# A change to a kernel

A Trainium2 kernel in raw Bass. Each change is traced through the code before it is run; then its result is given, and at the end why.

## The inputs

The reference program's inputs, by name, type and shape:

~~~text
x: float32 [2, 64, 1024]
ctx_4096: float32 [2, 1024, 1024]
L0_xattn_x1_scale: float32 [1]
L0_xattn_x1_zp: float32 [1]
L0_xattn_x2_scale: float32 [1]
L0_xattn_x2_zp: float32 [1]
L0_attn_wq: float32 [1024, 1024]
L0_attn_bq: float32 [1024]
L0_attn_wk: float32 [1024, 256]
L0_attn_bk: float32 [256]
L0_attn_wv: float32 [1024, 256]
L0_attn_bv: float32 [256]
L0_ffn_A: float32 [64, 16, 1024]
L0_ffn_B: float32 [64, 1024, 16]
L0_ffn_Wr: float32 [64, 1024]
L1_xattn_affine_w: float32 [16]
L1_xattn_affine_b: float32 [1]
L1_attn_Wq: float32 [1024, 1024]
L1_attn_Wk: float32 [1024, 256]
L1_attn_Wv: float32 [1024, 256]
L1_attn_Wo: float32 [1024, 1024]
L1_ffn_route_w: float32 [8, 1024]
L1_ffn_A: float32 [8, 16, 1024]
L1_ffn_Bw: float32 [8, 1024, 16]
~~~

## The kernel

This version passes the check below. Parts that the changes do not touch are left out, as marked.

~~~python
from contextlib import ExitStack
import numpy as np
import concourse.bass as bass
from concourse import mybir
F32 = mybir.dt.float32
BF16 = mybir.dt.bfloat16
U32 = mybir.dt.uint32
ALU = mybir.AluOpType
ACT = mybir.ActivationFunctionType
AX = mybir.AxisListType
P = 128
NB = 2
S = 64
D = 1024
KT = D // P
HALF = 512
H, KV, DH = 32, 8, 32
DKV = KV * DH
NPTS = 1024
# ... lines 20 to 24 left out
EXPERTS, RANK = 64, 16
# ... lines 26 to 44 left out
C_ID, C_COS, C_SIN, C_MASK, C_IOTA, C_PCOL, C_SELJ, C_SELK = 0, 128, 160, 192, 256, 264, 265, 273
C_ALL = 289
def shape_constants():
# ... lines 48 to 53 left out
    c[:, C_COS:C_COS + DH] = np.tile(np.cos(ang), (1, 2))
# ... lines 55 to 64 left out
def build(nc, A, out):
    with ExitStack() as ctx:
        sems = {}
        def sem(name):
            if name not in sems:
                sems[name] = ctx.enter_context(nc.semaphore(name))
            return sems[name]
        def sb(name, shape, dt=F32):
            return ctx.enter_context(nc.sbuf_tensor(name, shape, dt))
# ... lines 74 to 78 left out
        xn = sb("xn", [P, D])
        xnT = sb("xnT", [P, D])
        bufX = sb("bufX", [P, 2048])
        bufY = sb("bufY", [P, 2048])
        bufZ = sb("bufZ", [P, 1280])
# ... lines 84 to 95 left out
        smx = sb("smx", [P, H])
        sden = sb("sden", [P, H])
# ... lines 98 to 101 left out
        rt = sb("rt", [P, 6 * EXPERTS])
        tbl = bufZ[:, 0:192].rearrange("p (t c) -> p t c", t=3)
        tpart = sb("tpart", [P, 3, 64], BF16)
        wsel = sb("wsel", [P, 32])
        meanT = sb("meanT", [P, P])
        turn = sb("turn", [P, 2 * DH])
# ... lines 108 to 113 stand in the diff
        h1 = sb("h1", [P, EXP1 + P])
        rsq = sb("rsq", [P, 1])
        onesr = bufY[0:1, 1536:1536 + P]
        scale_row = bufY[0:1, 1536 + P:1540 + P]
        xout = bufX[:, 0:D]
        wsum = bufY[:, 0:3 * HALF]
        ident = cst[:, C_ID:C_ID + P]
        cosb = cst[:, C_COS:C_COS + DH]
        sinb = cst[:, C_SIN:C_SIN + DH]
        maskb = cst[:, C_MASK:C_MASK + S]
# ... lines 124 to 128 left out
        r1, r2, d1, d2, ss = (sc2[:, i:i + 1] for i in range(5))
        banks = ctx.enter_context(nc.psum_tensor("banks", [P, 4 * NPTS], F32))
        pair = [banks[:, NPTS * i:NPTS * (i + 1)] for i in range(4)]
        def dist_of(t):
            return pair[2 if t in (13, 15) else 0]
        bank = [pair[i // 2][:, (i % 2) * HALF:(i % 2 + 1) * HALF] for i in range(8)]
# ... lines 135 to 138 left out
        Wo = arc[:, :].rearrange("p (k n) -> p k n", k=KT)
# ... lines 140 to 142 left out
        Wkv1 = are[:, 8192:12288].rearrange("p (k n) -> p k n", k=KT)
        LOb = [are[:, 0:8192].bitcast(BF16), ring[:, :].bitcast(BF16)]
        a1raw = bufX[:, 0:D]
        b1raw = bufX[:, D:2 * D].rearrange("p (k i r) -> p k i r", k=EXP1, i=8)
        rwraw = bufY[0:EXP1, D:2 * D]
        wrraw = ard[0:EXPERTS, 0:1024]
        slot = [ring[:, 2048 * i:2048 * i + 2048] for i in range(4)]
        quant = bufZ[:, 0:1024].bitcast(U8).rearrange("p (i n) -> p i n", i=2)
        quant_x = bufZ[:, 1024:1280].bitcast(U8)
        def ctx_chunk(i):
            b, k, n = CHUNKS[i]
            return (ard if b else ring)[:, k * D:(k + n) * D]
        bias = bufY[0:1, 0:1536]
        c1T = xnT[:, :].bitcast(BF16).rearrange("p (k b m) -> p k b m", k=KT, b=NB)
        xnTk = xnT[:, :].rearrange("p (k m) -> p k m", k=KT)
        qT = bufZ[:, 0:1024].rearrange("p (c m) -> p c m", c=8)
# ... lines 159 to 164 stand in the diff
        def gathered(s0, s1, r):
            m = 2 * NN * (s1 - s0)
            o = NPTS * ((s0 + 2) % 4)
            return banks[:, o:o + m * 32].rearrange("p (m h r) -> p m h r", m=m, r=r)
        permuted = [(are if u < 4 else ring)[:, 1024 * (u % 4):1024 * (u % 4) + 1024] for u in range(8)] + [bperm[:, :]]
        def neighbours_of(s0, s1):
            p0 = GATHERED[s0]
            n4 = 2 * (p0 % 2)
            t = xnT[:, :].rearrange("p (j u b n k) -> p u b n k j", j=4, u=2, b=NB, n=4)
# ... lines 174 to 177 left out
        pts = bufX[:, 0:3 * w].rearrange("p (q m) -> p q m", q=3)
        left = bufX[:, 3 * w:6 * w].rearrange("p (q m) -> p q m", q=3)
        ptp = bufX[:, 6 * w:14 * w].bitcast(BF16)[:, 0:15 * w].rearrange("p (t q m) -> p t q m", t=5, q=3)
        feat = bufX[:, D:D + w * FEAT].rearrange("p (m f) -> p m f", m=w)
        FEAT_PAIR = (3, 1)
        w1T = knn_rows[:, 0:KT * (EXP1 + P)].rearrange("p (k n) -> p k n", k=KT)
        def layer_weights(l):
# ... lines 185 to 187 left out
            return (lambda k, h: Wq1[:, k, h * HALF:(h + 1) * HALF], lambda k: Wkv1[:, k, 0:DKV],
                    lambda k: Wkv1[:, k, DKV:2 * DKV])
        ctx_v = A["ctx_4096"].rearrange("b (k p) n -> b p k n", p=P)
# ... lines 191 to 194 left out
        def _(sp):
            def load(dst, src, name):
                sp.dma_start(dst, src).then_inc(sem(name), 16)
# ... lines 198 to 207 left out
            load(scal[:, 4:20], A["L1_xattn_affine_w"].partition_broadcast(P), "ld_affine")
            load(scal[:, 20:21], A["L1_xattn_affine_b"].partition_broadcast(P), "ld_affine")
            for n, (o, w) in (("L0_attn_wk", (D, DKV)), ("L0_attn_wq", (0, D)), ("L0_attn_wv", (D + DKV, DKV))):
                load(W0[:, :, o:o + w], A[n].rearrange("(k p) n -> p k n", p=P), "ld_" + n[-2:])
            sp.wait_ge(sem("ctx_quant"), 5)
            load(wrraw, A["L0_ffn_Wr"], "ld_wr")
            for i in range(4):
                load(slot[i].rearrange("p (c n) -> p c n", c=2),
                     A["L0_ffn_A"].rearrange("(c k) r d -> (k r) c d", c=KT)[:, 2 * i:2 * i + 2, :], f"ld_a{i}")
            for i in range(4):
                sp.wait_ge(sem("prep_filled"), 4 * i + 4)
                load(slot[i].rearrange("p (k n) -> p k n", k=16),
                     A["L0_ffn_B"].rearrange("k (p i) r -> p k (i r)", i=8)[:, 16 * i:16 * i + 16, :], f"ld_b{i}")
            sp.wait_ge(sem("qkv_done"), 1)
            load(Wkv1[:, :, 0:DKV], A["L1_attn_Wk"].rearrange("(k p) n -> p k n", p=P), "ld_wk")
            load(Wkv1[:, :, DKV:2 * DKV], A["L1_attn_Wv"].rearrange("(k p) n -> p k n", p=P), "ld_wv")
            sp.wait_ge(sem("stats_ready"), 3)
            load(a1raw, A["L1_ffn_A"].rearrange("e r d -> (e r) d"), "ld_f1")
            load(b1raw.rearrange("p k i r -> p k (i r)"), A["L1_ffn_Bw"].rearrange("k (p i) r -> p k (i r)", i=8), "ld_f1")
            load(rwraw, A["L1_ffn_route_w"], "ld_f1")
            def low_rows(i):
                t0, t1 = GROUPS[i]
                b, r = t0 // 8, slice((t0 % 8) * NN, (t0 % 8) * NN + (t1 - t0) * NN)
# ... lines 231 to 234 left out
                for q in range(t0 // 2, t1 // 2):
                    c = q % 4
                    load(LOb[b][:, 4096 * c:4096 * c + 4096],
                         lo_scratch[b, 32 * c:32 * c + 32, :].rearrange("p n -> (p n)").partition_broadcast(P), f"row_done{q}")
            low_rows(0)
            sp.wait_ge(sem("h0_filled"), 2)
            load(Wq1, A["L1_attn_Wq"].rearrange("(k p) n -> p k n", p=P), "ld_wq")
# ... lines 242 to 248 stand in the diff
            sp.wait_ge(sem("stored"), 32)
        @block.tensor
        def _(pe):
            mm, tp = nc.tensor.matmul, nc.tensor.transpose
            def dist(t):
                b, u, n4 = t // 8, (t // 4) % 2, t % 4
# ... lines 255 to 262 left out
                for h in range(2):
                    m = mm(dist_of(t)[:, h * HALF:(h + 1) * HALF], q, knn_R[b][:, h * HALF:(h + 1) * HALF], start=True, stop=True)
                m.then_inc(sem("dist_ready"), 1)
            def hold_clock(n, bk, low=0):
                for _ in range(n):
                    mm(bank[bk][low:P, 0:2 * P], idle_pat[:, low:P], idle_pat[:, :], start=True, stop=True)
            def transpose_points(b):
                for i in range(8):
                    m = tp(pair[FEAT_PAIR[b]][0:FEAT, i * P:(i + 1) * P], feat[:, 8 * b + i, :], ident)
                m.then_inc(sem(f"points{b}_filled"), 1)
            def transpose_x(n):
                for h in range(2):
                    pe.wait_ge(sem("xn_ready"), 2 * NORM_OF[n] + h + 1)
                    for k in range(4 * h, 4 * h + 4):
                        m = tp(bank[2 + h][:, (k % 4) * P:(k % 4 + 1) * P], xn[:, k * P:(k + 1) * P], ident)
                    m.then_inc(sem("xnT_filled"), 1)
            def prep(g, bk):
# ... lines 280 to 284 left out
                for q in range(4):
# ... lines 286 to 291 left out
                    m = tp(bank[bk][:, q * P:(q + 1) * P], src, ident)
# ... lines 293 to 297 left out
            def add_bias(g):
                k0, n = ((0, HALF), (HALF, HALF), (D, DKV), (D + DKV, DKV))[g]
                mm(qkv_out[g], onesr[:, :], bias[:, k0:k0 + n], start=True, stop=False)
            def transpose_low(i):
                t0, t1 = GROUPS[i]
                pe.wait_ge(sem("lo_ready"), i + 1)
                bk, o = LOW_AT[i]
# ... lines 305 to 371 stand in the diff
                pe.wait_ge(sem("xT_added"), EVEN_PICKS)
                project("kv", evens)
                pe.wait_ge(sem("xT_added"), len(PICKS))
                for h in range(2):
                    for k in range(4 * h, 4 * h + 4):
                        m = tp(bank[h][:, (k % 4) * P:(k % 4 + 1) * P], xnTk[:, k, :], ident)
                    m.then_inc(sem("mixed_filled"), 1)
                project("kv", odds)
                pe.wait_ge(sem("ld_wq"), 32)
                pe.wait_ge(sem("stats_ready"), 5)
                tp_mean = mv[:, 0:1].to_broadcast([P, P])
                mm(bank[6][:, 256:256 + P], tp_mean, ident, start=True, stop=True).then_inc(sem("mean_filled"), 1)
                project("q0", (0, 2))
# ... lines 385 to 435 stand in the diff
                    pe.wait_ge(sem(loaded), 16)
                    for k in range(KT):
                        if k in at:
                            dist(at[k])
                        m = mm(qkv_out[g], xnTk[:, k, :], w(k), start=False, stop=(k == KT - 1))
                    m.then_inc(sem(filled), 1)
                def queries_transposed(h):
                    pe.wait_ge(sem("rope_done"), 2 + h)
                    for c in range(4):
                        m = tp(bank[2 + h][:, c * P:(c + 1) * P], bufX[:, (4 * h + c) * P:(4 * h + c + 1) * P], ident)
                    m.then_inc(sem("qT_filled"), 1)
                def scores(r):
                    for a in range(2):
                        for j in range(4):
                            for b in range(NB):
                                m = mm(bank[2 + r][S * b:S * b + S, (4 * a + j) * S:(4 * a + j + 1) * S],
                                       qT[32 * r:32 * r + 32, 4 * a + j, S * b:S * b + S],
                                       kTt[32 * r:32 * r + 32, a, S * b:S * b + S], start=True, stop=True)
                    m.then_inc(sem("scores_filled"), 1)
                def probs_transposed(r):
                    pe.wait_ge(sem("probs_ready"), r + 1)
                    for c in range(4):
                        m = tp(bank[2 + r][:, c * P:(c + 1) * P], bufY[:, r * HALF + c * P:r * HALF + (c + 1) * P], ident)
                    m.then_inc(sem("PT_filled"), 1)
                def values(r):
                    pe.wait_ge(sem("PT_ready"), r + 1)
                    for c in range(4):
                        g = 4 * (c // 2) + r
                        o = (2 * g + c % 2) * DH
                        for dup in range(2):
                            for b in range(NB):
                                m = mm(bank[(2 if r // 2 else 6) + dup][S * b:S * b + S, o:o + DH],
                                       PT[S * dup:S * dup + S, r, c, S * b:S * b + S],
                                       vsb[S * dup:S * dup + S, b, g * DH:(g + 1) * DH], start=True, stop=True)
                    if r % 2:
                        m.then_inc(sem("attn_filled"), 1)
# ... lines 472 to 474 left out
                pe.wait_ge(sem("rope_done"), 1)
# ... lines 476 to 482 left out
                pe.wait_ge(sem("qkT_ready"), 3)
# ... lines 484 to 507 left out
            mm(bank[4][:, 0:4], onesr[:, :], scale_row, start=True, stop=True).then_inc(sem("scal_spread"), 1)
# ... lines 509 to 648 left out
            def add_x(h):
                mm(bank[4 + h][:, :], ident, x[:, h * HALF:(h + 1) * HALF], start=True, stop=False)
# ... lines 651 to 670 left out
            tp(bank[7][:, 0:P], xn[:, 0:P], ident).then_inc(sem("whT_filled"), 1)
# ... lines 672 to 676 left out
        def _(act):
            cp = nc.scalar.copy
# ... lines 679 to 684 left out
            def permute(u):
# ... lines 686 to 691 left out
                cp(permuted[u].rearrange("p (i k r) -> p i k r", i=8, k=8), src).then_inc(sem("perm_ready"), 1)
            def evac_prep(g, bk):
# ... lines 694 to 701 left out
                cp(dst, src).then_inc(sem("prep_evac"), 1)
            def first_attention():
                def evac_queries(h):
                    act.wait_ge(sem("qT_filled"), h + 1)
                    cp(bufZ[:, h * HALF:(h + 1) * HALF], bank[2 + h][:, :]).then_inc(sem("qkT_ready"), 1)
# ... lines 707 to 710 left out
                def evac_probs(r):
                    act.wait_ge(sem("PT_filled"), r + 1)
                    cp(bufX[:, r * HALF:(r + 1) * HALF], bank[2 + r][:, :]).then_inc(sem("PT_ready"), 1)
                act.wait_ge(sem("kT_filled"), 1)
                cp(bufZ[:, D:D + 2 * P], bank[6][:, 0:2 * P]).then_inc(sem("qkT_ready"), 1)
                evac_queries(0)
                act.wait_ge(sem("qkv_done"), 1)
                for b in range(NB):
                    for dup in range(2):
                        cp(vsb[S * dup:S * dup + S, b, :], bank[7][S * b:S * b + S, 0:DKV]).then_inc(sem("v_ready"), 1)
                evac_queries(1)
                act.wait_ge(sem("wrT_filled"), 1)
                cp(wrT[:, :, :].rearrange("p k e -> p (k e)"), bank[6][:, :]).then_inc(sem("wrT_ready"), 1)
# ... lines 724 to 738 left out
            def load(dst, src, name):
                act.dma_start(dst, src).then_inc(sem(name), 16)
# ... lines 741 to 757 left out
            nc.scalar.activation(quant_x, xn[:, :], ACT.Relu, bias=z1, scale=r1).then_inc(sem("x_quant"), 1)
# ... lines 759 to 761 left out
            for h in range(2):
                act.wait_ge(sem("xnT_filled"), h + 1)
                for b in range(NB):
                    src = bank[2 + h][:, :].rearrange("p (k m) -> p k m", k=4)[:, :, S * b:S * b + S]
                    cp(c1T[:, 4 * h:4 * h + 4, b, S * b:S * b + S], src).then_inc(sem("xnT_ready"), 1)
            for i in range(3, 7):
                scale_ctx(i)
            def column_sums(b):
                act.wait_ge(sem("xattn0_filled"), b + 1)
                o, s = S * b, S * (1 - b)
                for h in range(2):
                    nc.scalar.activation(bufX[o:o + S, h * HALF:(h + 1) * HALF], bank[4 + 2 * b + h][s:s + S, :],
                                         ACT.Copy, scale=sc2[s:s + S, 2:3]).then_inc(sem("colsum_ready"), 1)
# ... lines 775 to 780 left out
            def evac_stage(n):
                for h in range(2):
                    act.wait_ge(sem("xnT_filled"), 2 * n + h + 1)
                    cp(xnT[:, h * HALF:(h + 1) * HALF], bank[2 + h][:, :]).then_inc(sem("xnT_ready"), 1)
# ... lines 785 to 796 left out
            nc.scalar.activation(rt[:, 256:320], rt[:, 0:64], ACT.Exp, bias=rstd[:, 2:3]).then_inc(sem("route_exp"), 1)
# ... lines 798 to 806 left out
            for h in range(2):
                act.wait_ge(sem("hgT_filled"), h + 1)
                cp(xnT[:, h * HALF:(h + 1) * HALF], bank[2 + h][:, :]).then_inc(sem("hgT_ready"), 1)
# ... lines 810 to 814 left out
            for h in range(2):
                act.wait_ge(sem("f1_filled"), h + 1)
                cp(w1T[:, 4 * h:4 * h + 4, EXP1:EXP1 + P], bank[h][:, :].rearrange("p (k n) -> p k n", k=4))\
# ... lines 818 to 820 left out
            for h in range(2):
                act.wait_ge(sem("f1_filled"), h + 3)
                cp(BT1[:, h * HALF:(h + 1) * HALF], bank[h][:, :]).then_inc(sem("f1_evac"), 1)
            act.wait_ge(sem("f1_filled"), 5)
            cp(w1T[:, :, 0:EXP1], bank[0][:, 0:KT * EXP1].rearrange("p (k n) -> p k n", k=KT)).then_inc(sem("f1_evac"), 1)
            evac_stage(3)
            act.wait_ge(sem("mean_filled"), 1)
            nc.scalar.activation(meanT[:, :], bank[6][:, 256:256 + P], ACT.Copy, scale=-1.0).then_inc(sem("meanT_ready"), 1)
            act.wait_ge(sem("stats_ready"), 5)
# ... lines 830 to 869 stand in the diff
                act.wait_ge(sem("wo_filled"), h + 1)
                cp(x[:, h * HALF:(h + 1) * HALF], bank[4 + h][:, :]).then_inc(sem("new_x"), 1)
                act.wait_ge(sem("new_xT_filled"), h + 1)
                n = 256 if h else HALF
                cp(xnT[:, h * HALF:h * HALF + n], bank[2 + h][:, 0:n]).then_inc(sem("new_xT_ready"), 1)
            act.wait_ge(sem("whT_filled"), 1)
            cp(xnTk[:, 0, :], bank[7][:, 0:P]).then_inc(sem("whT_ready"), 1)
            act.wait_ge(sem("ffn1_filled"), 2)
            cp(xout[:, HALF:D], bank[5][:, :]).then_inc(sem("out1_ready"), 1)
        @block.vector
        def _(dve):
            v = nc.vector
            chain = [0]
            def link(ins):
                chain[0] += 1
                ins.then_inc(sem("dve_chain"), 1)
                dve.wait_ge(sem("dve_chain"), chain[0])
            def statistics(h, view=None):
                return v.bn_stats(stats[:, h, :], x[:, h * HALF:(h + 1) * HALF] if view is None else view)
            def aggregate(n, parts=2):
                v.bn_aggr(mv[:, :], stats[:, 0:parts, :]).then_inc(sem("stats_ready"), 1)
                dve.wait_ge(sem("stats_ready"), n + 1)
                v.tensor_scalar(negm[:, :], mv[:, 0:1], -1.0, None, ALU.mult).then_inc(sem("mean_ready"), 1)
            def normalise(n, meanwhile=None, parts=2):
# ... lines 894 to 897 left out
                for h in range(2):
                    c = slice(h * HALF, (h + 1) * HALF)
                    ins = v.tensor_scalar(xn[:, c], x[:, c], mv[:, 0:1], rstd[:, 0:1], ALU.subtract, ALU.mult)
                    ins.then_inc(sem("xn_ready" if n else "xn_normal"), 1)
                return ins
# ... lines 903 to 948 left out
            def rope(src, lo, g, cosb=cosb, sinb=sinb):
                hd, nr = DH // 2, src.shape[1] // (g * DH)
                ps = src.rearrange("p (r j d) -> p r j d", j=g, d=DH)
                flat, prod = bufX[:, lo:lo + nr * g * DH], bufZ[:, lo:lo + nr * g * DH]
                dst = flat.rearrange("p (j r d) -> p r j d", j=g, d=DH)
                a = prod.rearrange("p (j r d) -> p r j d", j=g, d=DH)
                def table(t, w):
                    return t.unsqueeze(1).unsqueeze(1).to_broadcast([P, nr, g, w])
                v.tensor_tensor(a, ps, table(cosb, DH), ALU.mult)
                v.tensor_tensor(dst[:, :, :, 0:hd], ps[:, :, :, hd:DH], table(sinb[:, 0:hd], hd), ALU.mult)
                link(v.tensor_tensor(dst[:, :, :, hd:DH], ps[:, :, :, 0:hd], table(sinb[:, hd:DH], hd), ALU.mult))
                v.tensor_tensor(flat, flat, prod, ALU.add).then_inc(sem("rope_done"), 1)
            def first_attention():
# ... lines 962 to 964 left out
                for h in range(2):
                    dve.wait_ge(sem("q_filled"), h + 1)
                    rope(bank[4 + h], h * HALF, 4)
                    search(*((29, 33), (33, 37))[h])
                for r in range(4):
                    dve.wait_ge(sem("scores_filled"), r + 1)
                    ps = bank[2 + r][:, :].rearrange("p (c m) -> p c m", c=8)
                    pd = bufY[:, r * HALF:(r + 1) * HALF].rearrange("p (c m) -> p c m", c=8)
                    mx = rt[:, 8 * r:8 * r + 8]
# ... lines 974 to 977 left out
                for r in range(4):
                    dve.wait_ge(sem("probs_ready"), r + 1)
                    ins = v.tensor_reduce(sdv[:, r], bufY[:, r * HALF:(r + 1) * HALF].rearrange("p (a j m) -> p a j m", a=2, j=4),
# ... lines 981 to 984 left out
                for n in range(2):
                    dve.wait_ge(sem("attn_filled"), n + 1)
                    rd = smx[:, :].rearrange("p (a n g u) -> p n a g u", a=2, n=2, g=4)[:, n]
                    ov = xn[:, :].rearrange("p (a n g u d) -> p n a g u d", a=2, n=2, g=4, u=2)[:, n]
                    for u in range(2):
                        b = bank[(2 if n else 6) + u].rearrange("p (a n g d) -> p n a g d", a=2, n=2, g=4)[:, n]
                        for a in range(2):
                            ins = v.tensor_tensor(ov[:, a, :, u, :], b[:, a], rd[:, a, :, u].unsqueeze(2).to_broadcast([P, 4, DH]),
# ... lines 993 to 996 left out
                    for a in range(2):
                        ins = v.bn_stats(stats[:, 2 * n + a, :], xs[:, a])
                link(ins)
            def features():
# ... lines 1001 to 1007 left out
                v.tensor_tensor(ptp[:, 2], left[:, :, :], ptp[:, 1], ALU.subtract).then_inc(sem("parts_ready"), 1)
# ... lines 1009 to 1014 left out
            def quantiser():
                dve.wait_ge(sem("scal_spread"), 1)
                link(v.tensor_copy(scal[:, 0:4], bank[4][:, 0:4]))
                v.reciprocal(sc2[:, 0:1], s1).then_inc(sem("scal_ready"), 1)
                v.reciprocal(sc2[:, 1:2], s2).then_inc(sem("scal_ready"), 1)
                v.tensor_scalar(sc2[:, 2:3], z1, -1.0, QMID, ALU.mult, ALU.add).then_inc(sem("scal_ready"), 1)
                v.tensor_scalar(sc2[:, 3:4], z2, -1.0, QMID, ALU.mult, ALU.add).then_inc(sem("scal_ready"), 1)
                v.tensor_tensor(sc2[:, 4:5], s1, s2, ALU.mult).then_inc(sem("scal_ready"), 1)
# ... lines 1023 to 1028 left out
            def left_rows():
                dve.wait_ge(sem("points0_filled"), 1)
                v.tensor_copy(knn_L[0].rearrange("r (p i) -> r p i", i=8),
                              pair[FEAT_PAIR[0]][0:KROWS, :].rearrange("r (i p) -> r p i", i=8)).then_inc(sem("rows_l0"), 1)
            normalise(0, left_rows)
            def sums():
                dve.wait_ge(sem("totals_filled"), 1)
                v.scalar_tensor_tensor(out=sc2[:, 6:7], in0=d1, scalar=float(D), in1=bank[2][:, 0:1],
                                       op0=ALU.mult, op1=ALU.add).then_inc(sem("totals_read"), 1)
# ... lines 1038 to 1045 left out
            for b in range(NB):
                dve.wait_ge(sem("xattn0_filled"), b + 1)
                o = S * b
                for h in range(2):
                    dve.wait_ge(sem("colsum_ready"), 2 * b + h + 1)
                    ins = v.scalar_tensor_tensor(out=bufX[o:o + S, D + h * HALF:D + (h + 1) * HALF],
                                                 in0=bank[4 + 2 * b + h][o:o + S, :], scalar=sc2[o:o + S, 7:8],
                                                 in1=bufX[o:o + S, h * HALF:(h + 1) * HALF], op0=ALU.add, op1=ALU.add)
                    if b:
# ... lines 1055 to 1058 left out
                        ins = statistics(h)
                if b == 0:
                    ins.then_inc(sem("sum0_free"), 1)
# ... lines 1062 to 1079 left out
            v.tensor_scalar(rstd[:, 2:3], v8[:, 2, 0:1], -1.0, None, ALU.mult).then_inc(sem("route_top"), 1)
# ... lines 1081 to 1105 left out
            for h in range(2):
# ... lines 1107 to 1113 left out
                ins = v.scalar_tensor_tensor(out=xv, in0=bank[6 + h][:, :], scalar=sc2[:, 11:12], in1=xv, op0=ALU.mult, op1=ALU.add)
                link(ins)
                ins = statistics(h)
# ... lines 1117 to 1119 left out
            for h in range(2):
                c = slice(h * HALF, (h + 1) * HALF)
                v.tensor_scalar(xn[:, c], x[:, c], mv[:, 0:1], None, ALU.subtract).then_inc(sem("xn_ready"), 1)
            v.tensor_tensor(shift3[:, :], mv[:, 0:1], scal[:, 20:21], ALU.add).then_inc(sem("shift_ready"), 1)
            dve.wait_ge(sem("rstd_ready"), 4)
            dve.wait_ge(sem("wsel_ready"), 1)
            v.tensor_scalar(wsel[:, 24:32], wsel[:, 16:24], rstd[:, 0:1], None, ALU.mult).then_inc(sem("wsel_scaled"), 1)
# ... lines 1127 to 1131 left out
            link(v.tensor_tensor(tbl[:, 1, :], tps, tpart[:, 0, :], ALU.subtract))
            link(v.tensor_copy(tpart[:, 1, :], tbl[:, 1, :]))
            v.tensor_tensor(tpart[:, 2, :], tbl[:, 1, :], tpart[:, 1, :], ALU.subtract).then_inc(sem("table_ready"), 1)
            def pick(s0, s1):
                m, c = 2 * NN * (s1 - s0), 2 * NN * GATHERED[s0]
                dve.wait_ge(sem("gather_filled"), s1)
                for s in range(3):
                    got = gathered(s0, s1, 16 >> s)
                    ins = v.copy_predicated(got[:, :, 0, :], hi_bits[:, s, c:c + m].unsqueeze(2)
                                            .to_broadcast([P, m, 16 >> s]), got[:, :, 1, :])
                    link(ins)
                dve.wait_ge(sem("xnT_ready"), 10)
                to = neighbours_of(s0, s1)
                v.tensor_tensor(to, gathered(s0, s1, 4)[:, :, 0, :], to, ALU.add).then_inc(sem("xT_added"), 1)
            dve.wait_ge(sem("hi_bits_set"), 3)
            for q0 in range(1, 6):
                onehot(GATHERED[q0])
            for i, (q0, q1) in enumerate(PICKS):
                pick(q0, q1)
                if i == 0:
                    onehot(GATHERED[6])
                    onehot(GATHERED[7])
            for h in range(2):
                dve.wait_ge(sem("mixed_filled"), h + 1)
                ins = statistics(h, bank[h][:, :])
            link(ins)
# ... lines 1158 to 1184 stand in the diff
            rope(bank[4], 0, 4, turn[:, 0:DH], turn[:, DH:2 * DH])
# ... lines 1186 to 1196 stand in the diff
            link(ins)
            v.bn_aggr(mv[:, :], stats[:, 0:2, :]).then_inc(sem("stats_ready"), 1)
            dve.wait_ge(sem("new_xT_filled"), 3)
            v.tensor_copy(xnT[:, 3 * 256:4 * 256], bank[1][:, 256:512]).then_inc(sem("new_xT_last"), 1)
            dve.wait_ge(sem("stats_ready"), 6)
            link(v.tensor_scalar(negm[:, :], mv[:, 0:1], -1.0, None, ALU.mult))
            dve.wait_ge(sem("w1c_ready"), 1)
            dve.wait_ge(sem("h1_filled"), 1)
            link(v.scalar_tensor_tensor(out=h1[:, :], in0=w1c[:, :], scalar=negm[:, :], in1=bank[6][:, 0:EXP1 + P],
                                        op0=ALU.mult, op1=ALU.add))
# ... lines 1207 to 1209 left out
            link(v.tensor_copy(rt[:, 8:9], idx[:, 0, 0:1]))
            dve.wait_ge(sem("rsq_ready"), 1)
            link(v.tensor_scalar(rt[:, 16:24], iota8, rt[:, 8:9], rsq[:, :], ALU.is_equal, ALU.mult))
            v.scalar_tensor_tensor(out=xn[:, 0:P].rearrange("p (e r) -> p e r", r=RANK),
                                   in0=h1[:, EXP1:EXP1 + P].rearrange("p (e r) -> p e r", r=RANK), scalar=v8[:, 2, 0:1],
                                   in1=rt[:, 16:24].unsqueeze(2).to_broadcast([P, EXP1, RANK]), op0=ALU.mult, op1=ALU.mult)\
# ... lines 1216 to 1219 left out
        def _(pool):
# ... lines 1221 to 1227 left out
            def power(n):
                pool.wait_ge(sem("stats_ready"), n + 1)
                g.tensor_scalar(veps[:, :], mv[:, 1:2], EPS, None, ALU.add).then_inc(sem("veps_ready"), 1)
                pool.wait_ge(sem("veps_ready"), n + 1)
                g.tensor_tensor(rstd[:, 0:1], veps[:, :], rstd[:, 1:2], ALU.pow).then_inc(sem("rstd_ready"), 1)
                if n in (1, 2):
                    pool.wait_ge(sem("rstd_ready"), n + 1)
                    pool.wait_ge(sem("mean_ready"), n)
                    for h in range(2):
                        c = slice(h * HALF, (h + 1) * HALF)
                        g.tensor_scalar(xn[:, c], x[:, c], negm[:, :], rstd[:, 0:1], ALU.add, ALU.mult).then_inc(sem("xn_ready"), 1)
# ... lines 1239 to 1242 left out
            for i, (b, k, n) in enumerate(CHUNKS):
                if i == 1:
                    pool.wait_ge(sem("x_quant"), 1)
                    g.tensor_scalar(xn[:, :], quant_x, 1.0, -QMID, ALU.mult, ALU.add).then_inc(sem("xn_ready"), 2)
                pool.wait_ge(sem("ctx_quant"), i + 1)
                g.tensor_scalar(c2[:, b, k:k + n, :].rearrange("p k n -> p (k n)"), quant[:, i % 2, 0:n * D], 1.0,
                                -QMID, ALU.mult, ALU.add).then_inc(sem("c2_ready"), 1)
            chain = [0]
            def column_totals(w, o):
                n = w.shape[2]
                for k in range(1, KT):
                    if k > 1:
                        pool.wait_ge(sem("pool_chain"), chain[0])
                    if k < KT - 1:
                        chain[0] += 1
# ... lines 1258 to 1263 stand in the diff
            power(3)
            pool.wait_ge(sem("ld_wq"), 32)
            pool.wait_ge(sem("f1_filled"), 5)
            pool.wait_ge(sem("onehot_ready"), PAIRS)
            column_totals(Wq1[:, :, 0:HALF], HALF)
            power(4)
            column_totals(Wq1[:, :, HALF:D], 2 * HALF)
            pool.wait_ge(sem("f1_evac"), 5)
            for k in range(1, KT):
                if k > 1:
                    pool.wait_ge(sem("w1_chain"), k - 1)
                g.tensor_tensor(w1s[:, :], w1T[:, 0, :] if k == 1 else w1s[:, :], w1T[:, k, :], ALU.add)\
# ... lines 1276 to 1278 left out
            g.tensor_tensor(rsq[:, :], rstd[:, 0:1], rstd[:, 0:1], ALU.mult).then_inc(sem("rsq_ready"), 1)
_INS = ["x", "ctx_4096", "L0_xattn_x1_scale", "L0_xattn_x1_zp", "L0_xattn_x2_scale", "L0_xattn_x2_zp",
        "L0_attn_wq", "L0_attn_bq", "L0_attn_wk", "L0_attn_bk", "L0_attn_wv", "L0_attn_bv",
        "L0_ffn_A", "L0_ffn_B", "L0_ffn_Wr", "L1_xattn_affine_w", "L1_xattn_affine_b",
        "L1_attn_Wq", "L1_attn_Wk", "L1_attn_Wv", "L1_attn_Wo", "L1_ffn_route_w", "L1_ffn_A", "L1_ffn_Bw"]
def kernel(**inputs):
# ... lines 1285 to 1292 left out
    out = nc.dram_tensor("out", (NB, S, D), F32, kind="ExternalOutput").ap()
# ... lines 1294 to 1296 left out
~~~

## The check

Each version is built for the chip and then run in the instruction-level simulator with its race detector on. The run must end, and the outputs must be finite and agree with the reference within bounds. A version can fail by a data race, a semaphore race, a deadlock, NaN or inf, wrong values, a read of memory that it has not written, or a refusal by the build. The simulator fills memory that was never written with NaN and refuses most reads of bytes that still belong to an earlier tile.

## Change 1, to the kernel above

~~~diff
--- before.py
+++ after.py
@@ -108,6 +108,8 @@
         shift3 = sb("shift3", [P, 1])
         veps = sb("veps", [P, 1])
         bperm = sb("bperm", [P, 2 * HALF])
+        identb = sb("identb", [P, P], BF16)
+        maskh = sb("maskh", [P, S], BF16)
         ones = sb("ones", [P, P])
         w1s = sb("w1s", [P, EXP1 + P])
         w1c = sb("w1c", [P, EXP1 + P])
@@ -159,6 +161,7 @@
         kTt = bufZ[:, 1024:1280].rearrange("p (a m) -> p a m", a=2)
         PT = bufX[:, :].rearrange("p (r c m) -> p r c m", r=4, c=4)
         PT_AT = (0, 3, 1, 2)
+        PROBS_AT = (0, 1, 3, 2)
         def half_of(u):
             return pair[u % 2][:, :].rearrange("p (r m) -> p r m", r=2)[:, :, 256 * (u // 2):256 * (u // 2) + 256]
         BT1 = knn_d[:, :]
@@ -242,7 +245,11 @@
             for i in range(1, len(GROUPS)):
                 low_rows(i)
             sp.wait_ge(sem("xT_added"), 3)
-            load(Wo, A["L1_attn_Wo"].rearrange("(k p) n -> p k n", p=P), "ld_wo")
+            for r2 in range(2):
+                for a in range(2):
+                    for jp in range(2):
+                        load(Wo[S * r2:S * r2 + S, 4 * a + 2 * jp:4 * a + 2 * jp + 2, :],
+                             A["L1_attn_Wo"].rearrange("(a i r j q) n -> r a j q i n", a=2, i=2, r=2, j=2)[r2, a, jp], "ld_wo")
             for h in range(2):
                 sp.wait_ge(sem(f"out{h}_ready"), 1)
                 sp.dma_start(out_v[:, h * HALF:(h + 1) * HALF], xout[:, h * HALF:(h + 1) * HALF]).then_inc(sem("stored"), 16)
@@ -305,67 +312,82 @@
                 tp(bank[bk][0:(t1 - t0) * NN, o:o + P], lof[:, t0 * NN:t1 * NN], ident).then_inc(sem("loT_filled"), 1)
             def second_attention():
                 wq = layer_weights(1)[0]
-                sides = {"kv": (bank[7], lambda k: Wkv1[:, k, :], 0), "q0": (bank[4], lambda k: wq(k, 0), HALF),
-                         "q1": (bank[5], lambda k: wq(k, 1), 2 * HALF)}
+                def half_queries(w, j):
+                    return w.rearrange("p (r j d) -> p r j d", r=4, j=2)[:, :, j]
+                sides = {"kv": (bank[7][:, :], lambda k: Wkv1[:, k, :], wsum[:, 0:HALF]),
+                         "q0": (bank[4][:, :], lambda k: wq(k, 0), wsum[:, HALF:2 * HALF])}
+                for j in range(2):
+                    sides["q1" + "ab"[j]] = (bank[5 - j][:, 0:256], lambda k, j=j: half_queries(wq(k, 1), j),
+                                             half_queries(wsum[:, 2 * HALF:3 * HALF], j))
                 def project(side, ks):
                     o, w, _ = sides[side]
                     for k in ks:
-                        mm(o[:, :], xnTk[:, k, :], w(k), start=(k == 0), stop=False)
+                        mm(o, xnTk[:, k, :], w(k), start=(k == 0), stop=False)
                 def take_mean(side, filled):
-                    o, _, c = sides[side]
-                    mm(o[:, :], meanT[:, :], wsum[:, c:c + HALF], start=False, stop=True).then_inc(sem(filled), 1)
-                def queries_transposed(a):
-                    pe.wait_ge(sem("rope_done"), 5 + a)
-                    for c in range(4):
-                        m = tp(bank[4 + a][:, c * P:(c + 1) * P], bufX[:, (4 * a + c) * P:(4 * a + c + 1) * P], ident)
+                    o, _, w = sides[side]
+                    mm(o, meanT[:, :], w, start=False, stop=True).then_inc(sem(filled), 1)
+                def queries_transposed(n):
+                    pe.wait_ge(sem("rope_done"), 5 + n)
+                    o, cs = ((bank[4], range(0, 4)), (bank[5], range(4, 6)), (bank[4], range(6, 8)))[n]
+                    for c in cs:
+                        m = tp(o[:, (c - cs[0]) * P:(c - cs[0] + 1) * P], bufX[:, c * P:(c + 1) * P], ident)
                     m.then_inc(sem("qT_filled"), 1)
+                def masks(u):
+                    for i in range(2):
+                        mm(half_of(u)[:, i].rearrange("p (j m) -> p j m", m=S), identb[:, :],
+                           maskh[:, :].unsqueeze(1).to_broadcast([P, 4, S]), start=True, stop=False)
                 def scores(u):
-                    a, rp = u // 2, u % 2
-                    pe.wait_ge(sem("qkT_ready"), 5 + a)
-                    for r2 in range(2):
-                        r = 2 * rp + r2
-                        for j in range(4):
+                    a, jp = u // 2, u % 2
+                    pe.wait_ge(sem("qkT_ready"), (5, 5, 6, 7)[u])
+                    masks(u)
+                    for n, r in enumerate((0, 2, 1, 3)):
+                        if n == 2:
+                            pe.wait_ge(sem("even_rows"), 2 * u + 2)
+                        for dup in range(2):
+                            o = 256 * a + (r % 2) * P + dup * S
                             for b in range(NB):
-                                m = mm(bank[r][S * b:S * b + S, (4 * a + j) * S:(4 * a + j + 1) * S],
-                                       qT[32 * r:32 * r + 32, 4 * a + j, S * b:S * b + S],
-                                       kTt[32 * r:32 * r + 32, a, S * b:S * b + S], start=True, stop=True)
+                                m = mm(bank[2 * (u % 2) + r // 2][S * b:S * b + S, o:o + S],
+                                       qT[32 * r:32 * r + 32, 4 * a + 2 * jp + dup, S * b:S * b + S],
+                                       kTt[32 * r:32 * r + 32, a, S * b:S * b + S], start=False, stop=(r % 2 + dup == 2))
+                        if n < 2:
+                            m.then_inc(sem("even_rows"), 1)
                     m.then_inc(sem("scores_filled"), 1)
                 def probs_transposed(u):
                     pe.wait_ge(sem("probs_ready"), 4 + u + 1)
                     for c in range(4):
-                        o = 256 * (u // 2) + c % 2 * P
-                        m = tp(bank[2 * (u % 2) + c // 2][:, o:o + P], bufY[:, u * HALF + c * P:u * HALF + (c + 1) * P], ident)
+                        o, i = 256 * (u // 2) + c % 2 * P, PROBS_AT[u] * HALF + c * P
+                        m = tp(bank[2 * (u % 2) + c // 2][:, o:o + P], bufY[:, i:i + P], ident)
                     m.then_inc(sem("PT_filled"), 1)
                 def values(u):
-                    a, rp = u // 2, u % 2
+                    a, jp = u // 2, u % 2
                     pe.wait_ge(sem("v_ready"), 8)
                     pe.wait_ge(sem("PT_ready"), 4 + u + 1)
-                    for c in range(4):
-                        r, jj = 2 * rp + c // 2, c % 2
-                        g = 4 * a + r
+                    for r in range(4):
+                        g, o = 4 * a + r, 256 * a + (2 * r + jp) * DH
                         for dup in range(2):
-                            o = 256 * a + (2 * r + jj) * DH
                             for b in range(NB):
                                 m = mm(bank[6 + dup][S * b:S * b + S, o:o + DH],
-                                       PT[S * dup:S * dup + S, PT_AT[u], c, S * b:S * b + S],
+                                       PT[S * dup:S * dup + S, PT_AT[u], r, S * b:S * b + S],
                                        vsb[S * dup:S * dup + S, b, g * DH:(g + 1) * DH], start=True, stop=True)
-                    if rp:
-                        m.then_inc(sem("attn_filled"), 1)
-                def heads_transposed(a):
-                    pe.wait_ge(sem("heads_ready"), a + 1)
-                    for c in range(4):
-                        m = tp(bank[0 if a else 4][:, c * P:(c + 1) * P], xn[:, (4 * a + c) * P:(4 * a + c + 1) * P], ident)
+                    m.then_inc(sem("attn_filled"), 1)
+                def heads_transposed(n):
+                    pe.wait_ge(sem("heads_ready"), n + 2)
+                    o, cs = ((bank[5], range(0, 4)), (bank[0], range(4, 6)), (bank[1], range(6, 8)))[n]
+                    for c in cs:
+                        m = tp(o[:, (c - cs[0]) * P:(c - cs[0] + 1) * P], xn[:, c * P:(c + 1) * P], ident)
                     m.then_inc(sem("oT_filled"), 1)
+                def add_x(h):
+                    mm(bank[4 + h][:, :], ident, x[:, h * HALF:(h + 1) * HALF], start=True, stop=False)
+                def out_projection(h, cs):
+                    for c in cs:
+                        m = mm(bank[4 + h][:, :], xnTk[:, c, :], Wo[:, c, h * HALF:(h + 1) * HALF], start=False, stop=(c == KT - 1))
+                    if cs[-1] == KT - 1:
+                        m.then_inc(sem("wo_filled"), 1)
                 def new_x_transposed():
                     pe.wait_ge(sem("new_x"), 1)
                     for k in range(4):
                         m = tp(bank[2][:, k * P:(k + 1) * P], x[:, k * P:(k + 1) * P], ident)
                     m.then_inc(sem("new_xT_filled"), 1)
-                def out_projection(h, cs):
-                    for c in cs:
-                        m = mm(bank[4 + h][:, :], xnTk[:, c, :], Wo[:, c, h * HALF:(h + 1) * HALF], start=(c == 0), stop=(c == KT - 1))
-                    if cs[-1] == KT - 1:
-                        m.then_inc(sem("wo_filled"), 1)
                 evens, odds = range(0, KT, 2), range(1, KT, 2)
                 pe.wait_ge(sem("ld_wk"), 32)
                 pe.wait_ge(sem("ld_wv"), 32)
@@ -385,51 +407,62 @@
                 pe.wait_ge(sem("wsum_ready"), 1)
                 pe.wait_ge(sem("meanT_ready"), 1)
                 take_mean("kv", "k_filled")
-                project("q0", (4, 6, 1, 3, 5, 7))
-                pe.wait_ge(sem("wsum_ready"), 2)
-                take_mean("q0", "q_filled")
-                project("q1", (0, 2))
+                project("q0", (4, 6, 1, 3))
                 pe.wait_ge(sem("rope_done"), 4)
                 for a in range(2):
                     m = tp(bank[6][:, a * P:(a + 1) * P], bufX[:, D + a * P:D + (a + 1) * P], ident)
                 m.then_inc(sem("kT_filled"), 1)
-                project("q1", (4, 6))
+                project("q0", (5, 7))
+                pe.wait_ge(sem("wsum_ready"), 2)
+                take_mean("q0", "q_filled")
+                project("q1a", (0, 2, 4, 6, 1))
                 queries_transposed(0)
-                project("q1", (1, 3))
+                project("q1a", (3, 5))
                 pe.wait_ge(sem("x_kept"), 2)
-                pe.wait_ge(sem("qkT_ready"), 4)
+                pe.wait_ge(sem("masks_set"), 2)
                 scores(0)
+                project("q1a", (7,))
+                pe.wait_ge(sem("wsum_ready"), 3)
+                take_mean("q1a", "q_filled")
                 scores(1)
-                project("q1", (5, 7))
-                pe.wait_ge(sem("wsum_ready"), 3)
-                take_mean("q1", "q_filled")
+                project("q1b", (0, 2, 4, 6))
                 probs_transposed(0)
+                project("q1b", (1, 3))
                 probs_transposed(1)
                 queries_transposed(1)
+                project("q1b", (5, 7))
+                take_mean("q1b", "q_filled")
                 values(0)
+                scores(2)
                 values(1)
-                scores(2)
+                queries_transposed(2)
                 heads_transposed(0)
                 scores(3)
-                pe.wait_ge(sem("ld_wo"), 16)
+                add_x(0)
+                add_x(1)
+                pe.wait_ge(sem("ld_wo"), 128)
                 pe.wait_ge(sem("oT_ready"), 1)
-                out_projection(0, range(0, 4))
+                out_projection(0, range(0, 3))
                 probs_transposed(2)
-                out_projection(1, range(0, 2))
+                out_projection(0, range(3, 4))
+                out_projection(1, range(0, 1))
+                values(2)
                 probs_transposed(3)
+                out_projection(1, range(1, 2))
+                heads_transposed(1)
+                values(3)
                 out_projection(1, range(2, 4))
-                values(2)
-                values(3)
+                pe.wait_ge(sem("oT_ready"), 2)
                 for h in range(2):
-                    mm(bank[4 + h][:, :], ident, x[:, h * HALF:(h + 1) * HALF], start=False, stop=False)
-                heads_transposed(1)
+                    out_projection(h, range(4, 6))
+                heads_transposed(2)
                 pe.wait_ge(sem("w1s_ready"), 1)
                 mm(bank[7][:, 0:EXP1 + P], ones[:, :], w1s[:, :], start=True, stop=True).then_inc(sem("w1c_filled"), 1)
-                pe.wait_ge(sem("oT_ready"), 2)
-                out_projection(0, range(4, KT))
-                out_projection(1, range(4, 6))
+                pe.wait_ge(sem("oT_ready"), 3)
+                out_projection(0, range(6, KT))
+                out_projection(1, range(6, 7))
                 new_x_transposed()
-                out_projection(1, range(6, KT))
+                out_projection(1, range(7, KT))
             def first_attention():
                 wq, wk, wv = layer_weights(0)
                 def project(g, w, filled, loaded, at=()):
@@ -830,40 +863,43 @@
             act.wait_ge(sem("shift_ready"), 1)
             for h in range(2):
                 nc.scalar.activation(x[:, h * HALF:(h + 1) * HALF], bank[h][:, :], ACT.Identity, bias=shift3[:, :])                    .then_inc(sem("x_kept"), 1)
-            def queries(a):
-                act.wait_ge(sem("qT_filled"), 3 + a)
-                cp(bufZ[:, a * HALF:(a + 1) * HALF], bank[4 + a][:, :]).then_inc(sem("qkT_ready"), 1)
+            def queries(n):
+                o, lo, w = ((bank[4], 0, HALF), (bank[5], HALF, 256), (bank[4], HALF + 256, 256))[n]
+                act.wait_ge(sem("qT_filled"), 3 + n)
+                cp(bufZ[:, lo:lo + w], o[:, 0:w]).then_inc(sem("qkT_ready"), 1)
             def exponentials(u):
                 act.wait_ge(sem("scores_shifted"), 4 + u + 1)
-                p = bufY[:, u * HALF:(u + 1) * HALF]
+                p = bufY[:, PROBS_AT[u] * HALF:(PROBS_AT[u] + 1) * HALF]
                 nc.scalar.activation(p, p, ACT.Exp, scale=ATTN_SCALE).then_inc(sem("probs_ready"), 1)
             def evac_probs(u):
                 act.wait_ge(sem("PT_filled"), 4 + u + 1)
                 cp(bufX[:, PT_AT[u] * HALF:(PT_AT[u] + 1) * HALF].rearrange("p (r m) -> p r m", r=2),
                    half_of(u)).then_inc(sem("PT_ready"), 1)
-            def evac_heads(a):
-                act.wait_ge(sem("oT_filled"), a + 1)
-                cp(xnT[:, a * HALF:(a + 1) * HALF], bank[0 if a else 4][:, :]).then_inc(sem("oT_ready"), 1)
+            def evac_heads(n):
+                o, lo, w = ((bank[5], 0, HALF), (bank[0], HALF, 256), (bank[1], HALF + 256, 256))[n]
+                act.wait_ge(sem("oT_filled"), n + 1)
+                cp(xnT[:, lo:lo + w], o[:, 0:w]).then_inc(sem("oT_ready"), 1)
             act.wait_ge(sem("kT_filled"), 2)
             cp(bufZ[:, D:D + 2 * P], bank[6][:, 0:256]).then_inc(sem("qkT_ready"), 1)
-            queries(0)
             act.wait_ge(sem("rstd_ready"), 5)
             act.wait_ge(sem("rope_done"), 4)
             for b in range(NB):
                 for dup in range(2):
                     nc.scalar.activation(vsb[S * dup:S * dup + S, b, :], bank[7][S * b:S * b + S, DKV:2 * DKV], ACT.Copy,
                                          scale=rstd[S * b:S * b + S, 0:1]).then_inc(sem("v_ready"), 1)
+            queries(0)
             exponentials(0)
             exponentials(1)
             evac_probs(0)
             evac_probs(1)
             queries(1)
+            queries(2)
             evac_heads(0)
             for u in (2, 3):
                 exponentials(u)
-            for u in (2, 3):
                 evac_probs(u)
             evac_heads(1)
+            evac_heads(2)
             act.wait_ge(sem("w1c_filled"), 1)
             cp(w1c[:, :], bank[7][:, 0:EXP1 + P]).then_inc(sem("w1c_ready"), 1)
             for h in range(2):
@@ -1158,27 +1194,29 @@
             v.bn_aggr(mv[:, :], stats[:, 0:2, :]).then_inc(sem("stats_ready"), 1)
             dve.wait_ge(sem("rstd_ready"), 5)
             link(v.tensor_scalar(turn[:, :], cst[:, C_COS:C_COS + 2 * DH], rstd[:, 0:1], None, ALU.mult))
-            rden = smx[:, :].rearrange("p (a s u) -> p a u s", a=2, u=2)
             def shift(u):
                 dve.wait_ge(sem("scores_filled"), 4 + u + 1)
-                pd = bufY[:, u * HALF:(u + 1) * HALF].rearrange("p (c m) -> p c m", c=8)
-                mx = rt[:, 8 * u:8 * u + 8]
-                link(v.tensor_tensor(pd.rearrange("p (r j) m -> p r j m", r=2), half_of(u).rearrange("p r (j m) -> p r j m", j=4),
-                                     maskb.unsqueeze(1).unsqueeze(1).to_broadcast([P, 2, 4, S]), ALU.add))
-                link(v.tensor_reduce(mx, pd, AX.X, ALU.max))
-                v.tensor_tensor(pd, pd, mx.unsqueeze(2).to_broadcast([P, 8, S]), ALU.subtract)\
+                pd = bufY[:, PROBS_AT[u] * HALF:(PROBS_AT[u] + 1) * HALF].rearrange("p (r j m) -> p r j m", r=2, j=4)
+                mx = rt[:, 8 * u:8 * u + 8].rearrange("p (r j) -> p r j", r=2)
+                sc = half_of(u).rearrange("p r (j m) -> p r j m", j=4)
+                link(v.tensor_reduce(mx, sc, AX.X, ALU.max))
+                v.tensor_tensor(pd, sc, mx.unsqueeze(3).to_broadcast([P, 2, 4, S]), ALU.subtract)\
                     .then_inc(sem("scores_shifted"), 1)
-            def divide(a):
-                for u in (2 * a, 2 * a + 1):
+            def denominators(us):
+                for u in us:
                     dve.wait_ge(sem("probs_ready"), 4 + u + 1)
-                    ins = v.tensor_reduce(sden[:, 8 * u:8 * u + 8], bufY[:, u * HALF:(u + 1) * HALF].rearrange("p (c m) -> p c m", c=8),
-                                          AX.X, ALU.add)
+                    p = bufY[:, PROBS_AT[u] * HALF:(PROBS_AT[u] + 1) * HALF].rearrange("p (c m) -> p c m", c=8)
+                    ins = v.tensor_reduce(sden[:, 8 * u:8 * u + 8], p, AX.X, ALU.add)
                 link(ins)
-                link(v.reciprocal(smx[:, 16 * a:16 * a + 16], sden[:, 16 * a:16 * a + 16]))
-                dve.wait_ge(sem("attn_filled"), 3 + a)
-                v.tensor_tensor(xn[:, a * HALF:(a + 1) * HALF].rearrange("p (s u d) -> p u s d", s=8, u=2),
-                                pair[3][:, :].rearrange("p (u a s d) -> p u a s d", u=2, a=2, s=8)[:, :, a],
-                                rden[:, a].unsqueeze(3).to_broadcast([P, 2, 8, DH]), ALU.mult).then_inc(sem("heads_ready"), 1)
+                c = slice(8 * us[0], 8 * us[-1] + 8)
+                link(v.reciprocal(smx[:, c], sden[:, c]))
+            def divide(u):
+                a, jp = u // 2, u % 2
+                dve.wait_ge(sem("attn_filled"), 2 + max(u, 1) + 1)
+                v.tensor_tensor(xn[:, 256 * u:256 * u + 256].rearrange("p (r v d) -> p v r d", r=4, v=2),
+                                pair[3][:, :].rearrange("p (v a r j d) -> p v a r j d", v=2, a=2, r=4, j=2)[:, :, a, :, jp],
+                                smx[:, 8 * u:8 * u + 8].rearrange("p (r v) -> p v r", r=4).unsqueeze(3)
+                                .to_broadcast([P, 2, 4, DH]), ALU.mult).then_inc(sem("heads_ready"), 1)
             dve.wait_ge(sem("k_filled"), 2)
             rope(bank[7][:, 0:DKV], D, 1, turn[:, 0:DH], turn[:, DH:2 * DH])
             dve.wait_ge(sem("q_filled"), 3)
@@ -1186,11 +1224,18 @@
             shift(0)
             shift(1)
             dve.wait_ge(sem("q_filled"), 4)
-            rope(bank[5], HALF, 4, turn[:, 0:DH], turn[:, DH:2 * DH])
+            rope(bank[5][:, 0:256], HALF, 2, turn[:, 0:DH], turn[:, DH:2 * DH])
+            denominators((0, 1))
+            dve.wait_ge(sem("q_filled"), 5)
+            rope(bank[4][:, 0:256], HALF + 256, 2, turn[:, 0:DH], turn[:, DH:2 * DH])
+            shift(2)
             divide(0)
-            shift(2)
+            divide(1)
+            denominators((2,))
             shift(3)
-            divide(1)
+            divide(2)
+            denominators((3,))
+            divide(3)
             for h in range(2):
                 dve.wait_ge(sem("new_x"), h + 1)
                 ins = statistics(h)
@@ -1258,6 +1303,8 @@
                     g.tensor_tensor(wsum[:, o:o + n], w[:, 0, :] if k == 1 else wsum[:, o:o + n], w[:, k, :], ALU.add)                        .then_inc(sem("pool_chain" if k < KT - 1 else "wsum_ready"), 1)
             power(1)
             power(2)
+            g.tensor_copy(identb[:, :], ident).then_inc(sem("masks_set"), 1)
+            g.tensor_copy(maskh[:, :], maskb).then_inc(sem("masks_set"), 1)
             pool.wait_ge(sem("ld_wk"), 32)
             pool.wait_ge(sem("ld_wv"), 32)
             column_totals(Wkv1, 0)
~~~

### Trace

1. Hunks in order.
   - Allocations: new `identb` [P,128] BF16 and `maskh` [P,64] BF16, 384 B per partition together.
   - `PROBS_AT = (0, 1, 3, 2)`: places the probabilities in `bufY`.
   - SP: `Wo` arrives in 8 DMAs on `ld_wo`, row-permuted.
   - PE `second_attention`: q1 is split into q1a (bank 5, columns 0:256) and q1b (bank 4, columns 0:256). Masks are added by matmul, the score layout is new, and semaphore `even_rows` is new. Heads go through banks 5, 0 and 1. `add_x` starts the output groups in banks 4 and 5, and the order is new.
   - ACT: `queries` and `evac_heads` take three parts each, and the order is changed.
   - DVE: `shift` reads PSUM directly; `denominators` and `divide(u)` run per u.
   - Pool: two copies increment `masks_set`.

2. `Wo` layout. Rows split as (a i r j q) with q = 1024/16 = 64. The row for kv group 4a+R, head 2jp+dup, element d is 512a+128R+64jp+32dup+d, with R = 2i+r. Its destination is partition 64r+q, chunk 4a+2jp+i. `divide` writes `xn` at 256u+64R+32v+d with u = 2a+jp, which is chunk 2u+R//2 = 4a+2jp+i and partition 64(R%2)+32v+d. These agree. 8 × 16 = 128 matches `pe.wait_ge(sem("ld_wo"), 128)`.

3. q1 split. `half_queries` gives [P,4,64], and column 128r+64j is the head pair of group r. Rope with g=2 has nr = 256/64 = 4 and writes chunks 4,5 at `bufX` 512 and chunks 6,7 at 768. `queries_transposed(1)` and `(2)` read exactly those. The matmul pairs a 2-D output with a 3-D moving operand of the same 256 elements; the Trainium skill does not say whether the builder compares ranks, so no verdict rests there.

4. Counters. `q_filled` stands at 2, then 3 (q0), 4 (q1a), 5 (q1b); DVE waits for 3, 4, 5. `rope_done` goes 4 (k), 5, 6, 7, and PE waits for 5+n. `qkT_ready` stands at 3, then 4 (kT), 5, 6, 7; `scores` waits for (5,5,6,7). `attn_filled` stands at 2, then 3..6; `divide` waits for 4,4,5,6. `heads_ready` reaches 1..4; PE waits for 2,3,4. All match.

5. Do the masked scores accumulate properly? `masks(u)` runs `start=True` over 256 columns in each of the two banks, setting the bits on those columns. For u=0, r=0 writes bank 0 columns 0:128 and r=2 writes bank 1; r=1 then writes bank 0 columns 128:256, all with `start=False`. No other matmul enters those banks in between, so each adds to the mask. The PSUM page of the Trainium skill says different row tiles must not be in one bank at once; r=1 follows r=0 in bank 0 only after `pe.wait_ge(sem("even_rows"), 2 * u + 2)`, which is 2 at u=0 and 8 at u=3. That closes it. `masks_set` 2 covers both operands before `scores(0)`. The mask's values are in lines left out.

6. `bufY`: does `shift` overwrite `wsum` too early? u=0 writes 0:512 after `k_filled`, and u=1 writes 512:1024 after `q_filled` 3. u=2 writes 1536:2048, outside `wsum`. u=3 writes 1024:1536 after DVE waited for `q_filled` 5, the last reader. Closed.

7. Bank 4. `queries_transposed(0)` fills it and ACT reads it in `queries(0)`; q1b starts there after `scores(0)` waited for `qkT_ready` 5. Rope 7 reads q1b, and `queries_transposed(2)` waits for `rope_done` 7. ACT `queries(2)` then reads columns 0:256, and `scores(3)` waits for 7 before `add_x(0)`. Closed for bank 4.

8. Banks 6 and 7. `values(2)` follows `heads_transposed(0)`, which waits for `heads_ready` 2, so `divide(1)` has finished reading. `values(3)` follows `heads_transposed(1)` with its wait for 3, so `divide(2)` has finished. The w1c matmul follows the wait for 4. No overlap remains there.

9. Bank 5. q1a is read by rope 6. `queries_transposed(1)` waits for `rope_done` 6, and ACT `queries(1)` reads it. `scores(2)` waits for `qkT_ready` 6, so `heads_transposed(0)` may write bank 5 columns 0:512. It increments `oT_filled` to 1. ACT then runs `cp(xnT[:, lo:lo+w], o[:, 0:w])` with `o = bank[5]`, w = 512, incrementing `oT_ready`.

10. What does PE do next? The order is `heads_transposed(0)`, `scores(3)`, `add_x(0)`, `add_x(1)`, wait `ld_wo` 128, wait `oT_ready` 1. `add_x(1)` is `mm(bank[4 + h][:, :], ident, x[...], start=True, stop=False)` with h=1: it overwrites all 512 columns of bank 5. Is there an earlier wait that implies the ACT copy ended? `scores(3)` waits for `qkT_ready` 7, given by `queries(2)`, which sits before `evac_heads(0)` in ACT's order. `even_rows` 8 comes from PE itself. `add_x` has no wait. The only wait on the copy, `pe.wait_ge(sem("oT_ready"), 1)`, comes after the write. The former code used bank 4 for these heads and began its output groups in banks 4 and 5 after that wait.

11. Consequence: the ACT read of bank 5 and the PE write of bank 5 cover the same bytes and nothing orders them. The PSUM page of the Trainium skill also counts TensorE writing and ScalarE reading one bank and quadrant together as a collision. If `add_x(1)` lands first, ACT copies x in place of the transposed heads.

12. Remaining places. `heads_transposed(1)` uses bank 0 after `values(2)` waited for `PT_ready` 7, and `heads_transposed(2)` uses bank 1 likewise. `evac_probs(2)` writes `bufX` 512:1024 after both query transposes. ACT's sequence exp 2, evac 2, exp 3, evac 3 meets PE's order without a cycle.

13. Weighing: counts, layouts and mask accumulation hold, and no deadlock appears. The missing order between `evac_heads(0)` and `add_x(1)` on bank 5 exists on every schedule, whatever the timing, so the race detector should report it before any comparison of values. Forecast: a data race on PSUM bank 5.

Verdict before the run: it fails with a data race (chance of passing: 4 in 100).

### Result

The version failed with a data race.

~~~text
PsumBankConflict: PSUM bank conflict (core 0): PE WRITE(banks) and the earlier Activation READ(banks) both use PSUM bank 5, partitions 0-31, and nothing orders them: the earlier instruction is Activation instruction #121 and engine PE is only synchronized with Activation instructions through #120.
Prior Instruction I-2212 : ACT TensorCopy wait:S[oT_filled]>=1 out=[dt.float32@xnT_set:[[1024, 128], [1, 512]]] in=[dt.float32@banks_set+2560:[[4096, 128], [1, 512]]]  update:S[oT_ready]++1
Current Instruction I-1874 :  PE Matmult out=[dt.float32@banks_set+2560:[[4096, 128], [1, 512]]] in=[dt.float32@x_set+512:[[1024, 128], [1, 512]], dt.float32@cst_set:[[289, 128], [1, 128]]] start_tensor_calc=True stop_tensor_calc=False tile_size=(128, 128) tile_position=(0, 0) 
~~~

## Trying a fix

Steps 9 to 11 found this fault. Activation instruction #121, I-2212, is `evac_heads(0)` reading `banks_set+2560`, bank 5; I-1874 is `add_x(1)` writing it, with PE synchronized only through #120. The write needs `oT_ready` 1 before it; `add_x(0)` uses bank 4, already covered by `qkT_ready` 7.

~~~diff
--- before.py
+++ after.py
@@ -440,7 +440,7 @@
                 scores(3)
                 add_x(0)
-                add_x(1)
                 pe.wait_ge(sem("ld_wo"), 128)
                 pe.wait_ge(sem("oT_ready"), 1)
+                add_x(1)
                 out_projection(0, range(0, 3))
                 probs_transposed(2)
~~~

`oT_ready` 1 is raised by the very copy that reads bank 5, so the write is now ordered after it, and `add_x(1)` still opens the group before `out_projection(1, range(0, 1))`. No count changes, no wait is added and `add_x(1)` carries no increment, so no cycle can appear. Banks 0 and 1 are next reused after `oT_ready` 3. The remaining risk is a second fault, in the mask accumulation or left-out lines, that this race hid. Chance of passing: 87 in 100.

The patched version passed the check.

The pass confirms the moved `add_x(1)`, the only edit; the patched version was not run on a chip. The patch cures the fault and gives up only issuing `add_x(1)` before the two waits. The forecast's "Banks 0 and 1 are next reused after `oT_ready` 3" is false: `probs_transposed(2)` writes both earlier, behind `probs_ready` 7. The results that `heads_transposed(1)` and `heads_transposed(2)` later leave there are not overwritten before PE has waited for `oT_ready` 3.

## Why change 1 failed

The rule is in the message and in the Trainium skill's PSUM page: accesses of two engines to one bank and quadrant must be ordered. Before the change the heads used bank 4, and both output groups started after the wait for `oT_ready` 1. A chip could be harmed too if the two accesses overlap or swap, by a collision or by x copied in place of the heads (not run).

The trace in hindsight. Step 10 decided it: it walked PE from `heads_transposed(0)` to `add_x(1)` and looked for a wait that covers the ACT copy. Steps 9 and 11 name the same copy and bank as the message.

Steps 9 to 11 hold. Recounted: `ld_wo` 8 × 16 = 128, `even_rows` 2 to 8, `attn_filled` 3 to 6, `heads_ready` 2, 3, 4 at PE.

Step 3 left the 2-D against 3-D operand ranks open; the build accepted them, since the simulator ran. The patched version keeps the mask matmuls, the split queries and the `Wo` layout, so the check accepts those. The mask's values in step 5 rested on left-out lines.

To carry over. When a change moves an intermediate result to another PSUM bank and also starts an accumulation early with `start=True`, check that the last reader of that bank is ordered, by a wait of its own or by one that implies it, before the first write of the new group, not only before the matmuls that use the copied data. The same holds for any other write by a second engine to that bank and quadrant.
